# A change to a kernel

A Trainium2 kernel in raw Bass. Each change is traced through the code before it is run; then its result is given, and at the end why.

## The inputs

The reference program's inputs, by name, type and shape:

~~~text
x: float32 [3125, 64]
src: int32 [103125]
dst: int32 [103125]
edge_attr_8: float32 [103125, 8]
edge_type_16: int32 [103125]
L0_gnn_W1l: float32 [64, 64]
L0_gnn_b1l: float32 [64]
L0_gnn_W1r: float32 [64, 64]
L0_gnn_W2l: float32 [64, 64]
L0_gnn_b2l: float32 [64]
L0_gnn_W2r: float32 [64, 64]
L1_gnn_weight: float32 [16, 64, 64]
L2_gnn_W1: float32 [64, 64]
L2_gnn_a1s: float32 [64]
L2_gnn_a1d: float32 [64]
L2_gnn_b1: float32 [64]
L2_gnn_W2: float32 [64, 64]
L2_gnn_a2s: float32 [64]
L2_gnn_a2d: float32 [64]
L2_gnn_b2: float32 [64]
L2_gnn_W3: float32 [64, 64]
L2_gnn_a3s: float32 [64]
L2_gnn_a3d: float32 [64]
L2_gnn_b3: float32 [64]
L3_gnn_W_self1: float32 [64, 64]
L3_gnn_W_neigh1: float32 [64, 64]
L3_gnn_b1: float32 [64]
L3_gnn_gamma1: float32 [64]
L3_gnn_beta1: float32 [64]
L3_gnn_W_self2: float32 [64, 64]
L3_gnn_W_neigh2: float32 [64, 64]
L3_gnn_b2: float32 [64]
L3_gnn_gamma2: float32 [64]
L3_gnn_beta2: float32 [64]
~~~

## The kernel

This version passes the check below. Parts that the changes do not touch are left out, as marked.

~~~python
import concourse.bass as bass
from concourse import mybir
from contextlib import ExitStack
FP32 = mybir.dt.float32
FP16 = mybir.dt.float16
BF16 = mybir.dt.bfloat16
I32 = mybir.dt.int32
U32 = mybir.dt.uint32
ALU = mybir.AluOpType
ACT = mybir.ActivationFunctionType
AX = mybir.AxisListType
N = 3125
D = 64
E = 103125
P = 125
NT = N // P
NC = 5
TC = NT // NC
CW = N // NC
ET = 128
GT = 4
# ... lines 22 to 25 left out
SIX = 6
# ... lines 27 to 29 left out
W = 20
AW = N + W + (N + W) % 2
# ... lines 32 to 34 left out
OFFSETS = (0, 1, 4, 2, 3, 5)
# ... lines 36 to 39 left out
PAD_DST = 1 << 20
MAGIC = 12582912.0
LO_SCALE = 2048.0
LN_EPS = 1e-5
RING = 5
LATE_LOOPS = 10
SCHUNK = (5, 5, 5, 5, 3, 2)
# ... lines 47 to 52 stand in the diff
GC = len(GCHUNK)
GSTART = [sum(GCHUNK[:c]) for c in range(GC)]
assert sum(GCHUNK) == NT
LEVELS = 64
WINDOWS = LEVELS - 1
WINDOW_BITS = 208
LOW_BIT = 27
BF16_STEP = 128
FP32_STEP = float(1 << 23)
# ... lines 62 to 64 left out
MATS = ["L0_W1l", "L0_W1r", "L0_W2l", "L0_W2r", "G_W1", "G_W2", "G_W3", "S_neigh1", "S_self1", "S_neigh2", "S_self2"]
VECS = ["L0_b1", "L0_b2", "G_as1", "G_as2", "G_as3", "G_ad1", "G_ad2", "G_ad3", "G_b1", "G_b2", "G_b3",
        "S_b1", "S_gamma1", "S_beta1", "S_b2", "S_gamma2", "S_beta2"]
class Chain:
    def __init__(self, eng, sem):
        self.eng, self.sem, self.count = eng, sem, 0
    def __call__(self, ins):
        ins.then_inc(self.sem, 1)
        self.count += 1
        self.eng.wait_ge(self.sem, self.count)
        return ins
def gnn(nc, x_in, dst_groups, src_groups, src_tiles, dst_tiles, type_tiles, mats_in, vecs_in, rel_in, out):
    ctx = ExitStack()
    with ctx:
        names = set()
        def sem(name, scope=None):
            assert name not in names, name
            names.add(name)
            return (scope or ctx).enter_context(nc.semaphore(name))
        def sb(name, shape, dt, scope=None):
            return (scope or ctx).enter_context(nc.sbuf_tensor(name, shape, dt))
        adj_all = sb("adj", [128, NT, AW], FP16)
        adj = adj_all[0:P, :, :]
        x_sb = sb("x_sb", [P, NT, D], FP32)
        mats = sb("mats", [128, len(MATS), D], FP32)
        ident = sb("ident", [128, 128], FP32)
        ident16 = sb("ident16", [128, 128], FP16)
        ones = sb("ones", [128, 128], FP32)
# ... lines 93 to 96 left out
        psum = ctx.enter_context(nc.psum_tensor("psum", [128, 8, 512], FP32))
        def mat(name, rows=D):
            return mats[0:rows, MATS.index(name), :]
        def vec(name):
            return vecs[:, VECS.index(name) - 2, :]
        def vec0(name):
            return vecs0[:, VECS.index(name), :]
        def over_tiles(ap2, n=NT):
            return ap2.unsqueeze(1).to_broadcast([P, n, D])
# ... lines 106 to 137 left out
        s_sg, s_key, s_keys, s_nodes = (sem(n, prep_sems) for n in ("src_groups_in", "keys_ready", "keys_stored", "node_iota"))
        s_dg, s_ti, s_x, s_mats, s_mats2, s_vecs = (sem(n, prep_sems) for n in (
            "dst_groups_in", "edge_tiles_in", "x_in_done", "mats_in_done", "mats_twice_done", "vecs_in_done"))
        s_zeroed, s_zeroed2 = sem("adj_zeroed_by_pool", prep_sems), sem("adj_zeroed_by_act", prep_sems)
# ... lines 142 to 145 left out
        s_zero_dma = sem("adj_zeroed_by_dma", prep_sems)
        s_iota, s_ident, s_ident2 = sem("iota_ready", prep_sems), sem("ident_zeroed", prep_sems), sem("ident_ready", prep_sems)
        s_chain, s_diag, s_basebc, s_span, s_spanall = (sem(n, prep_sems) for n in (
            "prep_chain", "diag_ready", "base_broadcast", "span_ready", "span_over_partitions"))
        block = nc.Block()
# ... lines 151 to 172 left out
            def _(pool):
                pool.iota(iota_i[:, :], pattern=[[1, W * NT]], base=0, channel_multiplier=0).then_inc(s_iota, 1)
                pool.iota(node_i, pattern=[[P, NT]], base=KEY_BASE, channel_multiplier=1).then_inc(s_nodes, 1)
                pool.memset(ident[:, :], 0.0).then_inc(s_ident, 1)
                pool.memset(ones[:, :], 1.0).then_inc(s_ident2, 1)
                pool.memset(adj_words[:, 0:pool_words], 0.0).then_inc(s_zeroed, 1)
                pool.wait_ge(s_zeroed, 1)
                pool.wait_ge(s_ident, 1)
                pool.affine_select(out=ident[:, :], in_=ident[:, :], compare_op=ALU.not_equal, fill=1.0, base=0,
                                   pattern=[[-1, 128]], channel_multiplier=1).then_inc(s_ident2, 1)
                pool.wait_ge(s_span, 1)
                pool.partition_all_reduce(gstat[:, 3, 1:2], gstat[:, 3, 0:1], 128,
                                          bass.bass_isa.ReduceOp.max).then_inc(s_spanall, 1)
            @block.scalar
            def _(act):
                act.memzero(adj_words[:, act_from:]).then_inc(s_zeroed2, 1)
                act.wait_ge(s_zeroed2, 1)
            @block.tensor
            def _(pe):
                pe.wait_ge(s_ident2, 2)
                pe.wait_ge(s_diag, 2)
                pe.matmul(psum[:, 0, 0:256], ones[:, :], diag[:, :, :], start=True, stop=True).then_inc(s_basebc, 1)
# ... lines 195 to 244 left out
        s_bchain, s_hot, s_sq, s_src, s_used, s_outer, s_written = (sem(n, build_scope) for n in (
            "build_chain", "col_hots_ready", "squares_ready", "src_hots_ready", "hots_used", "outer_done", "window_written"))
        passes = nc.values_load(npass[0:1, 0:1], min_val=1, max_val=N // W + 1)
        with nc.Fori(0, passes):
            with nc.Block() as block:
                @block.sync
                def _(sp):
                    for loaded in (s_mats, s_mats2, s_vecs, s_x):
                        sp.wait_ge(loaded, 16)
# ... lines 254 to 287 left out
                def _(act):
                    def squares(g, at):
                        for t in range(ACT_TILES[at]):
                            last = act.activation(square[:, at, t, :], iota_h[:, 0:128], ACT.Square,
                                                  bias=lo_tab[:, bass.ds(g * GT + t, 1)])
                        last.then_inc(s_sq, 1)
                    def relus(g, at):
                        act.wait_ge(s_sq, g + 1)
                        act.activation(src_hot[:, at, 0:ACT_TILES[at], :], square[:, at, 0:ACT_TILES[at], :],
                                       ACT.Relu, bias=1.0, scale=-2.0).then_inc(s_src, 1)
# ... lines 298 to 325 left out
                def _(pe):
                    def group(g, at, first=False):
# ... lines 328 to 330 left out
                        sums = psum[:, at, 0:W * NT]
# ... lines 332 to 354 left out
        def layer_norm_relu(tag, h, tmp, loops=None, dmas=()):
            s_c, s_centred, s_squared, s_var, s_std = (sem(f"{tag}_ln_{n}") for n in ("chain", "centred", "squared", "var", "std"))
            with nc.Block() as block:
                if dmas:
                    s_moved = sem(tag + "_moved")
                    @block.sync
                    def _(sp):
                        for to, origin in dmas:
                            sp.dma_start(to, origin).then_inc(s_moved, 16)
                        sp.wait_ge(s_moved, 16 * len(dmas))
                if loops is not None:
                    s_loops = sem(tag + "_self_loops")
                    @block.gpsimd
                    def _(pool):
                        flat = adj[:, :, :].rearrange("p t n -> p (t n)")
                        with pool.Fori(0, loops) as t:
                            own = flat[:, bass.ds(t * (AW + P), P)]
                            pool.tensor_tensor(own, own, ident[0:P, 0:P], ALU.subtract).then_inc(s_loops, 1)
                        pool.wait_ge(s_loops, loops)
                chunks = [slice(c * TC, (c + 1) * TC) for c in range(NC)]
                @block.vector
                def _(dve):
                    v = nc.vector
                    link = Chain(dve, s_c)
                    link(v.tensor_reduce(stat[:, 0, :], x_sb[:, :, :], AX.X, ALU.add))
                    link(v.tensor_scalar(stat[:, 0, :], stat[:, 0, :], 1.0 / D, None, ALU.mult))
                    for tiles in chunks:
                        v.tensor_tensor(tmp[:, tiles, :], x_sb[:, tiles, :], over_features(stat[:, 0, tiles], TC), ALU.subtract)\
                            .then_inc(s_centred, 1)
                    for c, tiles in enumerate(chunks):
                        dve.wait_ge(s_squared, c + 1)
                        link(v.tensor_reduce(stat[:, 1, tiles], h[:, tiles, :], AX.X, ALU.add))
                    v.tensor_scalar(stat[:, 1, :], stat[:, 1, :], 1.0 / D, LN_EPS, ALU.mult, ALU.add).then_inc(s_var, 1)
                    dve.wait_ge(s_std, 1)
                    link(v.reciprocal(stat[:, 3, :], stat[:, 2, :]))
                    link(v.scalar_tensor_tensor(h, tmp, 0.0, over_features(stat[:, 3, :]), ALU.max, ALU.mult))
                @block.tensor
                def _(pe):
                    pe.wait_ge(s_var, 1)
                    keep_busy(pe, 8)
                @block.scalar
                def _(act):
                    for c, tiles in enumerate(chunks):
                        act.wait_ge(s_centred, c + 1)
# ... lines 399 to 409 stand in the diff
                .rearrange("p (t q) -> p t q", q=128)
            by_tile = lambda ap: ap.rearrange("p (t q) -> p t q", q=P)
            chunks = [slice(c * TC, (c + 1) * TC) for c in range(NC)]
            groups = [slice(a, a + n) for a, n in zip(SSTART, SCHUNK)]
            with nc.Block() as block:
                if loops is not None:
                    @block.gpsimd
                    def _(pool):
                        for t in range(NT - loops, NT):
                            own = adj[:, t, t * P:(t + 1) * P]
                            pool.tensor_tensor(own, own, ident[0:P, 0:P], ALU.subtract).then_inc(s_less, 1)
                        pool.wait_ge(s_less, loops)
                @block.vector
                def _(dve):
                    v = nc.vector
                    link = Chain(dve, s_c)
                    def join(c):
                        n = SCHUNK[c]
                        dve.wait_ge(s_out, c + 1)
                        v.scalar_tensor_tensor(by_tile(stack[0:D, c % 2, 0:n * P]), blocks(c % 2)[D:2 * D, 0:n, 0:P],
                                               1.0 / LO_SCALE, by_tile(high[:, c % 2, 0:n * P]), ALU.mult, ALU.add)\
                            .then_inc(s_rows, 1)
                    def read(c):
                        n, tiles = SCHUNK[c], groups[c]
                        dve.wait_ge(s_z, c + 1)
                        zc = z[:, tiles, :]
# ... lines 436 to 480 stand in the diff
                            act.wait_ge(s_z, c - 1)
                        act.activation(by_tile(stack[D:2 * D, c % 2, 0:n * P]), blocks(3)[0:D, 0:n, 0:P], ACT.Copy)\
                            .then_inc(s_self, 1)
                        act.wait_ge(s_agg, c + 1)
# ... lines 485 to 490 stand in the diff
                        n, first = SCHUNK[c], SSTART[c] * P
                        near = min(n, 4)
                        if steps.start == 0:
                            if c >= 2:
                                pe.wait_ge(s_rows, c - 1)
                            if loops is not None and SSTART[c] + n > NT - loops:
                                pe.wait_ge(s_less, SSTART[c] + n - (NT - loops))
                        o = blocks(c % 2)
                        for k in steps:
                            if c == 0 and k % TC == 0:
                                pe.wait_ge(s_split, k // TC + 1)
                            last = pe.matmul(o[:, 0:near, 0:P], parts[:, k, :], by_tile(adj[:, k, first:first + near * P]),
                                             start=(k == 0), stop=(k == NT - 1), skip_group_check=True)
                            if n > near:
                                last = pe.matmul(o[:, near, 0:P], parts[:, k, :], adj[:, k, first + near * P:first + n * P],
# ... lines 506 to 508 left out
                    def transposes(c):
                        if c >= 1:
                            pe.wait_ge(s_self, c)
                        if mean:
                            pe.wait_ge(s_count, (SSTART[c] + SCHUNK[c] - 1) // TC + 1)
                        for t in range(SCHUNK[c]):
                            last = pe.transpose(blocks(3)[0:D, t, 0:P], own_rows[:, SSTART[c] + t, :], ident[0:P, 0:P])
                        last.then_inc(s_t, 1)
                    def project(c):
                        pe.wait_ge(s_rows, c + 1)
                        pe.wait_ge(s_self, c + 1)
                        if c >= 2:
                            pe.wait_ge(s_zc, c - 1)
                        for t in range(SCHUNK[c]):
                            last = pe.matmul(psum[0:P, 4 + c % 2, t * D:(t + 1) * D], stack[:, c % 2, t * P:(t + 1) * P], w,
                                             start=True, stop=True)
                        last.then_inc(s_z, 1)
                    for c in range(SC):
                        turn_at = TURN_AT[c] if c else NT - 4
                        project_at = PROJECT_SAGE_AT[c]
                        for at in range(NT):
                            spmm(c, range(at, at + 1))
                            if at == turn_at:
# ... lines 532 to 538 stand in the diff
        with nc.Block() as block:
            @block.sync
            def _(sp):
                sp.dma_start(adj_saved, adj_tail).then_inc(s_spill, 16)
                for done in (s_sg, s_key, s_keys, s_nodes, s_dg, s_ti, s_x, s_mats, s_mats2, s_vecs, s_zeroed, s_zeroed2, s_zero_dma, s_iota,
                             s_ident, s_ident2, s_chain, s_diag, s_basebc, s_span, s_spanall):
                    sp.sem_clear(done)
        prep_sems.close()
        with ExitStack() as scope:
            h = sb("l0_h", [P, NT, D], FP32, scope)
            z = sb("l0_z", [P, NT, D], FP32, scope)
            stack = sb("l0_stack", [2 * D, 2, CW], FP32, scope)
            high = sb("l0_high", [D, 2, CW], FP32, scope)
            parts = sb("l0_parts", [P, NT, 2 * D], FP16, scope)
            layer_norm_relu("l0", h[:, :, :], z[:, :, :])
            def relu_and_squares(link, tiles):
                v, zc, hc = nc.vector, z[:, tiles, :], h[:, tiles, :]
# ... lines 556 to 558 left out
            sage_layer("l0a", h[:, :, :], stack, high, parts, None, z[:, :, :], vec0("L0_b1"), mat("L0_W1l", 2 * D),
                       False, after_chunk=relu_and_squares)
            s_c, s_nrm = sem("l0_norm_chain"), sem("l0_norm")
            with nc.Block() as block:
                @block.tensor
                def _(pe):
                    keep_busy(pe, 9)
                @block.vector
                def _(dve):
                    v = nc.vector
                    link = Chain(dve, s_c)
                    dve.wait_ge(s_nrm, 1)
                    link(v.tensor_scalar(stat[:, 1, :], stat[:, 1, :], 1e-12, None, ALU.max))
                    link(v.reciprocal(stat[:, 2, :], stat[:, 1, :]))
                    link(v.tensor_tensor(h[:, :, :], z[:, :, :], over_features(stat[:, 2, :]), ALU.mult))
                @block.scalar
                def _(act):
                    act.activation(stat[:, 1, :], stat[:, 0, :], ACT.Sqrt).then_inc(s_nrm, 1)
            sage_layer("l0b", h[:, :, :], stack, high, parts, None, z[:, :, :], vec0("L0_b2"), mat("L0_W2l", 2 * D),
                       False)
            add_residual(nc, sem("l0_residual"), x_sb, z)
# ... lines 580 to 607 left out
        s_moved, s_centred, s_squared, s_var, s_std, s_lc, s_norm, s_hp, s_hs, s_lp, s_table = (sem("l1_" + n) for n in (
            "x_saved", "ln_centred", "ln_squared", "ln_var", "ln_std", "ln_chain", "normalised", "high_parts", "h_scaled",
            "low_parts", "table_stored"))
        s_rel, s_relc, s_pz = (sem("l1_" + n) for n in ("weights_in", "weights_scaled", "zeroed_by_pool"))
# ... lines 612 to 614 left out
        chunks = [slice(c * TC, (c + 1) * TC) for c in range(NC)]
        cut = 112
        with nc.Block() as block:
            @block.sync
            def _(sp):
                sp.dma_start(x_saved, x_flat).then_inc(s_moved, 16)
                sp.dma_start(rel[0:D, :, :], rel_in).then_inc(s_rel, 16)
                sp.dma_start(rel[D:2 * D, :, :], rel_in).then_inc(s_rel, 16)
                for c, tiles in enumerate(chunks):
                    sp.wait_ge(s_lp, c + 1)
                    sp.dma_start(rows[0:cut, tiles, :], h_parts[0:cut, tiles, :]).then_inc(s_table, 16)
                    sp.dma_start(rows[cut:P, tiles, :], h_parts[cut:P, tiles, :]).then_inc(s_table, 16)
                sp.wait_ge(s_table, 32 * NC)
            @block.scalar
            def _(act):
                for c, tiles in enumerate(chunks):
                    act.wait_ge(s_centred, c + 1)
                    act.activation(h[:, tiles, :], tmp[:, tiles, :], ACT.Square).then_inc(s_squared, 1)
                act.wait_ge(s_var, 1)
                act.activation(stat[:, 2, :], stat[:, 1, :], ACT.Sqrt).then_inc(s_std, 1)
                act.wait_ge(s_rel, 32)
                act.activation(rel[D:2 * D, :, :], rel[D:2 * D, :, :], ACT.Copy, scale=1.0 / LO_SCALE).then_inc(s_relc, 1)
                act.wait_ge(s_moved, 16)
                for c, tiles in enumerate(chunks):
                    act.wait_ge(s_norm, c + 1)
                    act.activation(h_parts[:, tiles, 0:D], h[:, tiles, :], ACT.Copy).then_inc(s_hp, 1)
                    act.activation(tmp[:, tiles, :], h[:, tiles, :], ACT.Copy, scale=LO_SCALE).then_inc(s_hs, 1)
                act.wait_ge(s_relc, 1)
            @block.gpsimd
            def _(pool):
                pool.memset(aggT[:, :], 0.0).then_inc(s_pz, 1)
                pool.wait_ge(s_pz, 1)
# ... lines 647 to 680 left out
        s_gc, s_ix0, s_ix, s_tick, s_hot, s_asq, s_ahot, s_z, s_zs, s_sum, s_added, s_sel, s_selmm, s_picked, s_pT, s_turned = (
# ... lines 682 to 699 left out
        with nc.Fori(0, passes):
            with nc.Block() as block:
# ... lines 702 to 751 left out
                def _(act):
                    def square(j, pos):
                        slot = pos % 3
                        act.activation(hot[:, slot, 0, :], rf[:, :], ACT.Square, scale=-1.0,
                                       bias=col_tab[:, bass.ds(j * (SIX * GT) + OFFSETS[pos] * GT, 1)]).then_inc(s_asq, 1)
# ... lines 757 to 808 left out
                def _(pe):
                    def z(j, pos):
                        n = SIX * j + pos
                        slot, bank = pos % 3, pos % 2
# ... lines 813 to 875 left out
                def _(dve):
# ... lines 877 to 898 left out
                    def add_window(j, pos, base, half):
# ... lines 900 to 904 left out
                        v.tensor_tensor(win, win, psum[0:D, SUMS[half], pos * W:(pos + 1) * W], ALU.add).then_inc(s_added, 1)
# ... lines 906 to 967 left out
                    dve.wait_ge(s_added, G)
# ... lines 969 to 971 left out
            for eng, used in ((nc.sync, (s_gc, s_ix0, s_ix, s_tick, s_hot, s_asq)),
# ... lines 973 to 975 left out
                for done in used:
                    eng.sem_clear(done)
# ... lines 978 to 981 left out
        with ExitStack() as scope:
# ... lines 983 to 987 left out
            asd = sb("gat_scores", [P, 2, 2, NT], FP32, scope)
            node = sb("gat_node", [P, 7, NT], FP32, scope)
            levels = sb("gat_levels", [P, NT, LEVELS], BF16, scope)
            starts_i = sb("gat_window_starts_i", [P, WINDOWS], I32, scope)
            starts = sb("gat_window_starts", [P, WINDOWS], FP32, scope)
            rr = sb("gat_shifts", [P, 2, NT], FP32, scope)
            ext = sb("gat_ext", [P, 8], FP32, scope)
            attention(nc, sem, dict(
                inv_deg=inv_deg, adj=adj, psum=psum, ident=ident, x_sb=x_sb, x_flat=x_flat, aggT=aggT, vecs=vecs, deg=deg, stat=stat, ring=ring,
                hT=hT, asd=asd, node=node, rr=rr, ext=ext, wx=wx, levels=levels, starts_i=starts_i, starts=starts, adj_all=adj_all, keep_busy=keep_busy, over_features=over_features, feats=(hx, o_all),
                x_saved=x_saved, adj_saved=adj_saved, vecs_in=vecs_in[:, 2 * D:],
                x_kept=free[0:P, 0:2 * NT * D].bitcast(FP32).rearrange("p (t d) -> p t d", d=D),
                w=lambda layer: mat(f"G_W{layer + 1}"), w_all=mats[0:D, MATS.index("G_W1"):MATS.index("G_W3") + 1, :],
                bias_all=vecs[:, VECS.index("G_b1") - 2:VECS.index("G_b3") - 1, :], vec=vec))
        with ExitStack() as scope:
            h = sb("l3_h", [P, NT, D], FP32, scope)
            z = sb("l3_z", [P, NT, D], FP32, scope)
# ... lines 1005 to 1113 stand in the diff
    levels, starts_i, starts = b["levels"], b["starts_i"], b["starts"]
    codes = levels[:, :, 0:WINDOWS].bitcast(mybir.dt.int16)
    over_features = b["over_features"]
    a_unit, k_s, bits, m_log, neg_a_s, rsum, a_base = (node[:, k, :] for k in range(7))
    feats = b["feats"]
    h_in = feats[1][:, :, 0:D]
    ring_flat = ring[:, :, :].rearrange("p a b -> p (a b)")
# ... lines 1121 to 1134 left out
    chunks = [slice(c * TC, (c + 1) * TC) for c in range(NC)]
# ... lines 1136 to 1140 left out
    s = {n: sem("gat_" + n) for n in names}
    s_tail = {t: sem(f"gat_tail_back{t}") for t in range(TAIL, NT)}
# ... lines 1143 to 1156 left out
    def pair(bank, rows=P):
# ... lines 1158 to 1170 left out
    with nc.Block() as block:
        @block.sync
        def _(sp):
# ... lines 1174 to 1181 left out
            sp.wait_ge(s["x_added"], NC)
# ... lines 1183 to 1190 left out
        def _(dve):
            v = nc.vector
            def add_aggregate():
                link = Chain(dve, s["ln_chain"])
                for c, tiles in enumerate(chunks):
                    dve.wait_ge(s["agg_transposed"], c + 1)
                    part = psum[0:P, c % 2, 0:TC * D].rearrange("p (t d) -> p t d", d=D)
                    v.tensor_tensor(x_sb[:, tiles, :], x_kept[:, tiles, :], part, ALU.add).then_inc(s["x_added"], 1)
# ... lines 1199 to 1201 left out
            def layer_norm(link):
# ... lines 1203 to 1209 left out
                v.tensor_scalar(stat[:, 1, :], stat[:, 1, :], 1.0 / D, LN_EPS, ALU.mult, ALU.add).then_inc(s["ln_var"], 1)
# ... lines 1211 to 1222 left out
                    v.tensor_tensor(w_tmp, w, b["vec"](f"{name}{layer + 1}")[0:D], ALU.mult).then_inc(s["w_chain"], 1)
# ... lines 1224 to 1264 left out
            def degrees_in(g):
                sums = level_sums_of(g)[:, :, WINDOWS]
# ... lines 1267 to 1310 left out
            def absorb(g, i):
                layer, c = divmod(g, GC)
                tiles = tiles_of(c)
                count = GCHUNK[c]
# ... lines 1315 to 1455 left out
        def _(pe):
            def aggregate_back(c):
                if c >= 2:
                    pe.wait_ge(s["x_added"], c - 1)
                for t in range(TC):
                    at = c * CW + t * P
# ... lines 1462 to 1478 left out
            def level_sum(g, i):
# ... lines 1480 to 1487 left out
                at = (GSTART[c] + t) * P
# ... lines 1489 to 1492 left out
            def row(r, bank, c, done):
                for t in range(GCHUNK[c]):
                    at = GSTART[c] + t
# ... lines 1496 to 1505 left out
            def product(g, k):
# ... lines 1507 to 1514 left out
                sums, hx = pair(sums_of(g), D + 1), feats[layer % 2]
# ... lines 1516 to 1578 left out
def add_residual(nc, s_res, x_sb, z, width=D):
    with nc.Block() as block:
        @block.vector
        def _(dve):
            nc.vector.tensor_tensor(x_sb[:, :, :], x_sb[:, :, :], z[:, :, 0:width], ALU.add).then_inc(s_res, 1)
            dve.wait_ge(s_res, 1)
def kernel(**inputs):
# ... lines 1586 to 1593 left out
    def groups(v, pad):
# ... lines 1595 to 1597 left out
    mats = [a["L0_gnn_W1l"].T, a["L0_gnn_W1r"].T, a["L0_gnn_W2l"].T, a["L0_gnn_W2r"].T,
# ... lines 1599 to 1621 left out
~~~

## The check

Each version is built for the chip and then run in the instruction-level simulator with its race detector on. The run must end, and the outputs must be finite and agree with the reference within bounds. A version can fail by a data race, a semaphore race, a deadlock, NaN or inf, wrong values, a read of memory that it has not written, or a refusal by the build. The simulator fills memory that was never written with NaN and refuses most reads of bytes that still belong to an earlier tile.

## Change 1, to the kernel above

~~~diff
--- before.py
+++ after.py
@@ -47,6 +47,7 @@
 SC = len(SCHUNK)
 SSTART = [sum(SCHUNK[:c]) for c in range(SC)]
 assert sum(SCHUNK) == NT and max(SCHUNK) == TC
+BOUND_AT = 22
 TURN_AT, PROJECT_SAGE_AT = (5,) * (SC - 1) + (9,), (11,) * (SC - 1) + (20,)
 GCHUNK = [3, 6, 6, 6, 4]
 GWIDE = max(GCHUNK) * 125
@@ -399,11 +400,20 @@
                         act.activation(h[:, tiles, :], tmp[:, tiles, :], ACT.Square).then_inc(s_squared, 1)
                     act.wait_ge(s_var, 1)
                     act.activation(stat[:, 2, :], stat[:, 1, :], ACT.Sqrt).then_inc(s_std, 1)
-        def sage_layer(tag, h, stack, high, parts, scale, z, bias, w, mean, after_chunk=None, column_sums=None, loops=None):
+        REFERENCE, TOTALS = slice(0, D), slice(0, 2 * D)
+        def sage_layer(tag, h, stack, high, parts, affine, z, bias, w, mean, after_chunk=None, moments=None, loops=None):
             s_scaled, s_high, s_split, s_count, s_t, s_self, s_agg, s_out, s_rows, s_z, s_zc, s_c = (sem(f"{tag}_{n}") for n in (
                 "features_scaled", "high_parts_ready", "parts_ready", "features_counted", "transposed", "self_rows_ready",
                 "aggregated", "high_sums_out", "sums_joined", "projected", "projection_read", "sage_chain"))
-            s_sums = sem(f"{tag}_column_sums")
+            if affine is not None:
+                s_gained, s_bent = sem(f"{tag}_gained"), sem(f"{tag}_bent")
+            if moments is not None:
+                both, bn, shifted_bias = moments["both"], moments["bn"], moments["shifted_bias"]
+                s_sums, s_ref, s_squared, s_both, s_total, s_var, s_std = (sem(f"{tag}_{n}") for n in (
+                    "column_sums", "first_chunk_summed", "squared", "moments_by_chunk", "moments_summed", "variance", "deviation"))
+                bounds = moments["bounds"]
+                if bounds is not None:
+                    s_bound, s_col = sem(f"{tag}_bound"), sem(f"{tag}_bound_transposed")
             s_less = None if loops is None else sem(f"{tag}_loops_removed")
             own_rows = z if mean else h
             blocks = lambda half: psum[:, 2 * half:2 * half + 2, :].rearrange("p a b -> p (a b)")\
@@ -436,45 +446,107 @@
                         pa = psum[0:P, 4 + c % 2, 0:n * D].rearrange("p (t d) -> p t d", d=D)
                         if mean:
                             link(v.tensor_tensor(zc, pa, over_features(inv_deg[:, tiles], n), ALU.mult))
-                            v.tensor_tensor(zc, zc, over_tiles(bias, n), ALU.add).then_inc(s_zc, 1)
+                            v.tensor_tensor(zc, zc, over_tiles(bias if moments is None or c == 0 else shifted_bias, n), ALU.add)\
+                                .then_inc(s_zc, 1)
                         else:
                             v.tensor_tensor(zc, pa, over_tiles(bias, n), ALU.add).then_inc(s_zc, 1)
-                        if column_sums is not None:
+                        if moments is not None:
                             dve.wait_ge(s_zc, c + 1)
-                            v.tensor_reduce(column_sums[:, c, :], zc.rearrange("p t d -> p d t"), AX.X, ALU.add).then_inc(s_sums, 1)
+                            by_feature = zc.rearrange("p t d -> p d t")
+                            if c == 0:
+                                v.tensor_reduce(both[:, 0, 0, :], by_feature, AX.X, ALU.add).then_inc(s_sums, 1)
+                                dve.wait_ge(s_ref, 1)
+                                link(v.tensor_scalar(bn[:, 0, :], psum[0:P, 5, REFERENCE], 1.0 / (n * P), None, ALU.mult))
+                                link(v.tensor_tensor(shifted_bias, bias, bn[:, 0, :], ALU.subtract))
+                                link(v.tensor_tensor(zc, zc, over_tiles(bn[:, 0, :], n), ALU.subtract))
+                            v.tensor_reduce(both[:, c, 0, :], by_feature, AX.X, ALU.add).then_inc(s_sums, 1)
                         if after_chunk is not None:
                             dve.wait_ge(s_zc, c + 1)
                             after_chunk(link, tiles)
-                    for c, tiles in enumerate(chunks):
-                        if scale is None:
+                    def square_sums(c):
+                        dve.wait_ge(s_squared, c + 1)
+                        v.tensor_reduce(both[:, c, 1, :], h[:, groups[c], :].rearrange("p t d -> p d t"), AX.X, ALU.add)\
+                            .then_inc(s_both, 1)
+                    def low(c, scaled):
+                        tiles = chunks[c]
+                        dve.wait_ge(s_high, c + 1)
+                        v.scalar_tensor_tensor(parts[:, tiles, D:2 * D], parts[:, tiles, 0:D], -LO_SCALE, scaled[:, tiles, :],
+                                               ALU.mult, ALU.add).then_inc(s_split, 1)
+                    def gained(c):
+                        tiles = chunks[c]
+                        v.tensor_tensor(z[:, tiles, :], z[:, tiles, :], over_tiles(affine[0], TC), ALU.mult).then_inc(s_gained, 1)
+                    def moved(c):
+                        tiles = chunks[c]
+                        dve.wait_ge(s_gained, c + 1)
+                        v.tensor_tensor(z[:, tiles, :], z[:, tiles, :], over_tiles(affine[1], TC), ALU.add).then_inc(s_scaled, 1)
+                    def bent(c):
+                        zc = z[:, chunks[c], :]
+                        dve.wait_ge(s_scaled, c + 1)
+                        v.scalar_tensor_tensor(h[:, chunks[c], :], zc, 0.01, zc, ALU.mult, ALU.max).then_inc(s_bent, 1)
+                    if affine is None:
+                        for c, tiles in enumerate(chunks):
                             link(v.tensor_scalar(z[:, tiles, :], h[:, tiles, :], LO_SCALE, None, ALU.mult))
-                        else:
-                            v.scalar_tensor_tensor(z[:, tiles, :], h[:, tiles, :], LO_SCALE, over_tiles(scale, TC),
-                                                   ALU.mult, ALU.mult).then_inc(s_scaled, 1)
-                            dve.wait_ge(s_scaled, c + 1)
-                        dve.wait_ge(s_high, c + 1)
-                        v.scalar_tensor_tensor(parts[:, tiles, D:2 * D], parts[:, tiles, 0:D], -LO_SCALE, z[:, tiles, :],
-                                               ALU.mult, ALU.add).then_inc(s_split, 1)
+                            low(c, z)
+                    else:
+                        for c in range(NC):
+                            gained(c)
+                            moved(c)
+                            if c >= 1:
+                                low(c - 1, h)
+                            bent(c)
+                        low(NC - 1, h)
                     dve.wait_ge(s_split, NC)
                     if mean:
                         for tiles in chunks:
                             v.tensor_tensor(z[:, tiles, :], h[:, tiles, :], over_features(deg[:, tiles], TC), ALU.mult)\
                                 .then_inc(s_count, 1)
+                    if moments is not None and bounds is not None:
+                        gamma, beta, b0, b1 = moments["gamma"], moments["beta"], bounds["bound"][:, 0, :], bounds["bound"][:, 1, :]
+                        link(v.scalar_tensor_tensor(b0, gamma, -1.0, gamma, ALU.mult, ALU.max))
+                        link(v.scalar_tensor_tensor(b1, beta, -1.0, beta, ALU.mult, ALU.max))
+                        link(v.scalar_tensor_tensor(b0, b0, float(int(N ** 0.5) + 1), b1, ALU.mult, ALU.add))
+                        link(v.tensor_scalar(b0, b0, 1e-30, None, ALU.max))
+                        v.tensor_scalar(b1, b0, 1.0 / LO_SCALE, None, ALU.mult).then_inc(s_bound, 1)
+                        link(v.reciprocal(bn[:, 0, :], b0))
+                        link(v.tensor_scalar(bn[:, 0, :], bn[:, 0, :], LO_SCALE, None, ALU.mult))
+                        link(v.tensor_tensor(moments["gain"], gamma, bn[:, 0, :], ALU.mult))
+                        link(v.tensor_tensor(moments["offset"], beta, bn[:, 0, :], ALU.mult))
+                        dve.wait_ge(s_col, 1)
+                        link(v.tensor_copy(bounds["column"], psum[:, 5, 0:1]))
+                        link(v.tensor_scalar(bounds["w"], bounds["w"], bounds["column"], None, ALU.mult))
                     for c in range(SC):
                         join(c)
+                        if moments is not None and c >= 1:
+                            square_sums(c - 1)
                         read(c)
                     dve.wait_ge(s_zc, SC)
-                    if column_sums is not None:
-                        dve.wait_ge(s_sums, SC)
+                    if moments is not None:
+                        square_sums(SC - 1)
+                        mean_of, var_of, work = bn[:, 0, :], bn[:, 1, :], bn[:, 2, :]
+                        dve.wait_ge(s_total, 1)
+                        link(v.tensor_scalar(bn[:, 0:2, :].rearrange("p k d -> p (k d)"), psum[0:P, 7, TOTALS], 1.0 / N, None, ALU.mult))
+                        link(v.tensor_tensor(work, mean_of, mean_of, ALU.mult))
+                        link(v.tensor_tensor(var_of, var_of, work, ALU.subtract))
+                        v.tensor_scalar(var_of, var_of, 0.0, LN_EPS, ALU.max, ALU.add).then_inc(s_var, 1)
+                        dve.wait_ge(s_std, 1)
+                        link(v.reciprocal(work, work))
+                        link(v.tensor_tensor(moments["gain"], moments["gain"], work, ALU.mult))
+                        link(v.tensor_tensor(work, mean_of, moments["gain"], ALU.mult))
+                        link(v.tensor_tensor(moments["offset"], moments["offset"], work, ALU.subtract))
                 @block.scalar
                 def _(act):
                     for c, tiles in enumerate(chunks):
-                        if scale is None:
+                        if affine is None:
                             act.activation(parts[:, tiles, 0:D], h[:, tiles, :], ACT.Copy).then_inc(s_high, 1)
                         else:
-                            act.wait_ge(s_scaled, c + 1)
-                            act.activation(parts[:, tiles, 0:D], z[:, tiles, :], ACT.Copy,
+                            act.wait_ge(s_bent, c + 1)
+                            act.activation(parts[:, tiles, 0:D], h[:, tiles, :], ACT.Copy,
                                            scale=1.0 / LO_SCALE).then_inc(s_high, 1)
+                    def squares(c):
+                        if c == 0:
+                            act.wait_ge(s_sums, 2)
+                        act.wait_ge(s_zc, c + 1)
+                        act.activation(h[:, groups[c], :], z[:, groups[c], :], ACT.Square).then_inc(s_squared, 1)
                     for c, n in enumerate(SCHUNK):
                         act.wait_ge(s_t, c + 1)
                         if c >= 2:
@@ -485,6 +557,12 @@
                         if c >= 2:
                             act.wait_ge(s_rows, c - 1)
                         act.activation(by_tile(high[:, c % 2, 0:n * P]), blocks(c % 2)[0:D, 0:n, 0:P], ACT.Copy).then_inc(s_out, 1)
+                        if moments is not None and c >= 1:
+                            squares(c - 1)
+                    if moments is not None:
+                        squares(SC - 1)
+                        act.wait_ge(s_var, 1)
+                        act.activation(bn[:, 2, :], bn[:, 1, :], ACT.Sqrt).then_inc(s_std, 1)
                 @block.tensor
                 def _(pe):
                     def spmm(c, steps):
@@ -532,7 +610,24 @@
                                 transposes(c)
                             if at == project_at and c >= 1:
                                 project(c - 1)
+                            if moments is not None and at == BOUND_AT and c == 0 and bounds is not None:
+                                pe.wait_ge(s_bound, 1)
+                                pe.transpose(psum[:, 5, 0:P], bounds["bound"].rearrange("p k d -> p (k d)"), ident[0:P, 0:P])\
+                                    .then_inc(s_col, 1)
+                            if moments is not None and at == BOUND_AT and c == 1:
+                                pe.wait_ge(s_sums, 1)
+                                pe.matmul(psum[0:P, 5, REFERENCE], ones[0:P, 0:P], both[:, 0, 0, :], start=True, stop=True)\
+                                    .then_inc(s_ref, 1)
+                    def add_moments(c):
+                        pe.wait_ge(s_sums, c + 2)
+                        pe.wait_ge(s_both, c + 1)
+                        return pe.matmul(psum[0:P, 7, TOTALS], ones[0:P, 0:P], both[:, c, :, :].rearrange("p k d -> p (k d)"),
+                                         start=(c == 0), stop=(c == SC - 1))
                     project(SC - 1)
+                    if moments is not None:
+                        for c in range(SC):
+                            last = add_moments(c)
+                        last.then_inc(s_total, 1)
         adj_saved = nc.dram_tensor("adj_saved", [P, (NT - TAIL) * AW], FP16, kind="Internal").ap()
         adj_tail = adj[:, TAIL:NT, :].rearrange("p t n -> p (t n)")
         s_spill = sem("adj_tail_saved")
@@ -1005,109 +1100,60 @@
             stack = sb("l3_stack", [2 * D, 2, CW], FP32, scope)
             high = sb("l3_high", [D, 2, CW], FP32, scope)
             bn = sb("l3_bn", [P, 3, D], FP32, scope)
-            sums = sb("l3_sums", [P, SC, D], FP32, scope)
-            square_sums = sb("l3_square_sums", [P, NC, D], FP32, scope)
+            both = sb("l3_moments", [P, SC, 2, D], FP32, scope)
             bound = sb("l3_bound", [P, 2, D], FP32, scope)
-            inverse = sb("l3_inverse_bound", [P, D], FP32, scope)
-            bound_col = sb("l3_bound_col", [128, 2], FP32, scope)
-            def batch_norm_lrelu(tag, gamma, beta, last=False):
-                s_c, s_mean, s_centred, s_squared, s_sq, s_sumsq, s_var, s_std = (sem(f"{tag}_{n}") for n in (
-                    "bn_chain", "bn_mean", "bn_centred", "bn_squared", "bn_squares_summed", "bn_sum_squares", "bn_var", "bn_std"))
-                chunks = [slice(c * TC, (c + 1) * TC) for c in range(NC)]
-                if not last:
-                    s_bound, s_col = sem(f"{tag}_bound"), sem(f"{tag}_bound_transposed")
-                else:
-                    s_scaled, s_moved, s_final = (sem(f"{tag}_{n}") for n in ("bn_scaled", "bn_shifted", "bn_final"))
-                    s_added = sem("l3_residual")
-                    s_out = [sem(f"out_stored{c}") for c in range(NC)]
-                with nc.Block() as block:
-                    @block.tensor
-                    def _(pe):
-                        def over_nodes(bank, parts_of, count, ready, done):
-                            for c in range(count):
-                                if ready is not None:
-                                    pe.wait_ge(ready, c + 1)
-                                end = pe.matmul(psum[0:P, bank, 0:D], ones[0:P, 0:P], parts_of[:, c, :], start=(c == 0),
-                                                stop=(c == count - 1))
-                            end.then_inc(done, 1)
-                        over_nodes(4, sums, SC, None, s_mean)
-                        over_nodes(1, square_sums, NC, s_sq, s_sumsq)
-                        if not last:
-                            pe.wait_ge(s_bound, 1)
-                            pe.transpose(psum[:, 0, 0:P], bound[:, :, :].rearrange("p k d -> p (k d)"), ident[0:P, 0:P])\
-                                .then_inc(s_col, 1)
-                    @block.scalar
-                    def _(act):
-                        for c, tiles in enumerate(chunks):
-                            act.wait_ge(s_centred, c + 1)
-                            act.activation(h[:, tiles, :], z[:, tiles, :], ACT.Square).then_inc(s_squared, 1)
-                        act.wait_ge(s_var, 1)
-                        act.activation(bn[:, 2, :], bn[:, 1, :], ACT.Sqrt).then_inc(s_std, 1)
-                    if last:
-                        @block.gpsimd
-                        def _(pool):
-                            for c, tiles in enumerate(chunks):
-                                pool.wait_ge(s_final, c + 1)
-                                pool.tensor_tensor(x_sb[:, tiles, :], x_sb[:, tiles, :], h[:, tiles, :], ALU.add).then_inc(s_added, 1)
-                        @block.sync
-                        def _(sp):
-                            for c, tiles in enumerate(chunks):
-                                sp.wait_ge(s_added, c + 1)
-                                sp.dma_start(out[:, tiles, :], x_sb[:, tiles, :]).then_inc(s_out[c], 16)
-                            for c in range(NC):
-                                sp.wait_ge(s_out[c], 16)
-                    @block.vector
-                    def _(dve):
-                        v = nc.vector
-                        link = Chain(dve, s_c)
-                        dve.wait_ge(s_mean, 1)
-                        link(v.tensor_scalar(bn[:, 0, :], psum[0:P, 4, 0:D], 1.0 / N, None, ALU.mult))
-                        for tiles in chunks:
-                            v.tensor_tensor(z[:, tiles, :], z[:, tiles, :], over_tiles(bn[:, 0, :], TC), ALU.subtract)\
-                                .then_inc(s_centred, 1)
-                        for c, tiles in enumerate(chunks):
-                            dve.wait_ge(s_squared, c + 1)
-                            v.tensor_reduce(square_sums[:, c, :], h[:, tiles, :].rearrange("p t d -> p d t"), AX.X, ALU.add)\
-                                .then_inc(s_sq, 1)
-                        if not last:
-                            b0, b1 = bound[:, 0, :], bound[:, 1, :]
-                            link(v.scalar_tensor_tensor(b0, gamma, -1.0, gamma, ALU.mult, ALU.max))
-                            link(v.scalar_tensor_tensor(b1, beta, -1.0, beta, ALU.mult, ALU.max))
-                            link(v.scalar_tensor_tensor(b0, b0, float(int(N ** 0.5) + 1), b1, ALU.mult, ALU.add))
-                            link(v.tensor_scalar(b0, b0, 1e-30, None, ALU.max))
-                            v.tensor_copy(b1, b0).then_inc(s_bound, 1)
-                        dve.wait_ge(s_sumsq, 1)
-                        v.tensor_scalar(bn[:, 1, :], psum[0:P, 1, 0:D], 1.0 / N, LN_EPS, ALU.mult, ALU.add).then_inc(s_var, 1)
-                        if not last:
-                            link(v.reciprocal(inverse[:, :], b0))
-                            dve.wait_ge(s_col, 1)
-                            link(v.tensor_copy(bound_col[:, 0:1], psum[:, 0, 0:1]))
-                            w = mats[:, MATS.index("S_neigh2"), :]
-                            link(v.tensor_scalar(w[0:D], w[0:D], bound_col[0:D, 0:1], None, ALU.mult))
-                        dve.wait_ge(s_std, 1)
-                        link(v.reciprocal(bn[:, 0, :], bn[:, 2, :]))
-                        link(v.tensor_tensor(bn[:, 0, :], bn[:, 0, :], gamma, ALU.mult))
-                        if not last:
-                            link(v.tensor_tensor(z[:, :, :], z[:, :, :], over_tiles(bn[:, 0, :]), ALU.mult))
-                            link(v.tensor_tensor(z[:, :, :], z[:, :, :], over_tiles(beta), ALU.add))
-                            link(v.scalar_tensor_tensor(h[:, :, :], z[:, :, :], 0.01, z[:, :, :], ALU.mult, ALU.max))
-                        else:
-                            for c, tiles in enumerate(chunks):
-                                zc = z[:, tiles, :]
-                                v.tensor_tensor(zc, zc, over_tiles(bn[:, 0, :], TC), ALU.mult).then_inc(s_scaled, 1)
-                                dve.wait_ge(s_scaled, c + 1)
-                                v.tensor_tensor(zc, zc, over_tiles(beta, TC), ALU.add).then_inc(s_moved, 1)
-                                dve.wait_ge(s_moved, c + 1)
-                                v.scalar_tensor_tensor(h[:, tiles, :], zc, 0.01, zc, ALU.mult, ALU.max).then_inc(s_final, 1)
-                            dve.wait_ge(s_final, NC)
+            bound_col = sb("l3_bound_col", [128, 1], FP32, scope)
+            shifted_bias = sb("l3_shifted_bias", [P, D], FP32, scope)
+            affine = sb("l3_affine", [P, 2, D], FP32, scope)
             parts = sb("l3_parts", [P, NT, 2 * D], FP16, scope)
+            def moments_of(gain, offset, gamma, beta, bounds=None):
+                return dict(both=both, bn=bn, shifted_bias=shifted_bias[:, :], gain=gain, offset=offset, gamma=gamma, beta=beta,
+                            bounds=bounds)
             layer_norm_relu("l3", h[:, :, :], z[:, :, :], loops=NT - LATE_LOOPS)
-            sage_layer("l3a", h[:, :, :], stack, high, parts, None, z[:, :, :], vec("S_b1"), mat("S_neigh1", 2 * D),
-                       True, column_sums=sums, loops=LATE_LOOPS)
-            batch_norm_lrelu("l3a", vec("S_gamma1"), vec("S_beta1"))
-            sage_layer("l3b", h[:, :, :], stack, high, parts, inverse[:, :], z[:, :, :], vec("S_b2"), mat("S_neigh2", 2 * D),
-                       True, column_sums=sums)
-            batch_norm_lrelu("l3b", vec("S_gamma2"), vec("S_beta2"), last=True)
+            sage_layer("l3a", h[:, :, :], stack, high, parts, None, z[:, :, :], vec("S_b1"), mat("S_neigh1", 2 * D), True,
+                       moments=moments_of(affine[:, 0, :], affine[:, 1, :], vec("S_gamma1"), vec("S_beta1"), dict(
+                           bound=bound[:, :, :], column=bound_col[:, :], w=mat("S_neigh2", 2 * D))), loops=LATE_LOOPS)
+            sage_layer("l3b", h[:, :, :], stack, high, parts, (affine[:, 0, :], affine[:, 1, :]), z[:, :, :], vec("S_b2"),
+                       mat("S_neigh2", 2 * D), True, moments=moments_of(vec("S_gamma2"), vec("S_beta2"), None, None))
+            s_gained, s_moved, s_bent, s_added = (sem(f"l3_last_{n}") for n in ("gained", "moved", "bent", "residual"))
+            s_out = [sem(f"out_stored{c}") for c in range(NC)]
+            chunks = [slice(c * TC, (c + 1) * TC) for c in range(NC)]
+            with nc.Block() as block:
+                @block.vector
+                def _(dve):
+                    v = nc.vector
+                    def gained(c):
+                        zc = z[:, chunks[c], :]
+                        v.tensor_tensor(zc, zc, over_tiles(vec("S_gamma2"), TC), ALU.mult).then_inc(s_gained, 1)
+                    def moved(c):
+                        zc = z[:, chunks[c], :]
+                        dve.wait_ge(s_gained, c + 1)
+                        v.tensor_tensor(zc, zc, over_tiles(vec("S_beta2"), TC), ALU.add).then_inc(s_moved, 1)
+                    def bent(c):
+                        zc = z[:, chunks[c], :]
+                        dve.wait_ge(s_moved, c + 1)
+                        v.scalar_tensor_tensor(h[:, chunks[c], :], zc, 0.01, zc, ALU.mult, ALU.max).then_inc(s_bent, 1)
+                    def added(c):
+                        xc = x_sb[:, chunks[c], :]
+                        dve.wait_ge(s_bent, c + 1)
+                        v.tensor_tensor(xc, xc, h[:, chunks[c], :], ALU.add).then_inc(s_added, 1)
+                    for c in range(NC):
+                        gained(c)
+                        if c >= 1:
+                            bent(c - 1)
+                        moved(c)
+                        if c >= 1:
+                            added(c - 1)
+                    bent(NC - 1)
+                    added(NC - 1)
+                    dve.wait_ge(s_added, NC)
+                @block.sync
+                def _(sp):
+                    for c, tiles in enumerate(chunks):
+                        sp.wait_ge(s_added, c + 1)
+                        sp.dma_start(out[:, tiles, :], x_sb[:, tiles, :]).then_inc(s_out[c], 16)
+                    for c in range(NC):
+                        sp.wait_ge(s_out[c], 16)
 def attention(nc, sem, b):
     adj, psum, ident, x_sb, x_flat, aggT, vecs, deg, stat, ring, hT, asd, node, rr, ext, wx = (b[k] for k in (
         "adj", "psum", "ident", "x_sb", "x_flat", "aggT", "vecs", "deg", "stat", "ring", "hT", "asd", "node", "rr", "ext", "wx"))
~~~

### Trace

1. The diff, in order.
   - `BOUND_AT = 22` is new.
   - The `sage_layer` signature takes `affine` and `moments`. New semaphores are `s_gained`, `s_bent`, `s_ref`, `s_squared`, `s_both`, `s_total`, `s_var`, `s_std`, `s_bound`, `s_col`; `s_sums` is kept.
   - DVE: `read` gains a reference shift through `both`, `bn` and bank 5. New are `square_sums`, the affine pipeline on `z` and `h`, the bound computation, and the final statistics from bank 7.
   - ACT: parts are now copied from `h`; `squares` writes `h`; a Sqrt is added.
   - PE: a transpose and a matmul into bank 5, and `add_moments` into bank 7.
   - `batch_norm_lrelu` is removed; a final block applies gain and offset, adds the residual and stores.
   - Buffers: `both`, `affine`, `shifted_bias` come in; `sums`, `square_sums`, `inverse` go out.

2. Names and space. The old layers took 13+13+14+13 semaphores and the norms 10+17, so 80. Now it is 12+12+22+21 plus 4+5, so 76. Names such as `l3a_bound` existed only in the removed function, so the assert on `names` holds. Bytes per partition: 1536+1280+256+8 go and 3072+4+256+512 come, a growth of 764, which is small. In the l0 calls `bounds` is never bound, but every use is behind `moments is not None and`, which short-circuits.

3. Bound, l3a. `b0`, `b1` are linked up to the last `tensor_scalar(b1, ...)`, which raises `s_bound`. PE at c=0, step 22 waits for it, after `transposes(0)` at step 21 (`NT - 4`). Can this lock? DVE reaches `s_bound` after `s_split` and the `s_count` products, none of which need PE; PE then raises `s_col`, for which DVE waits before `join(0)`. No cycle. The transpose of [125, 128] fills [128, 125] of bank 5. Column 0 holds b0 on partitions 0..63 and b0/2048 on 64..127, all written. `tensor_copy` and the pointer scalar [128, 1] on `w` [128, 64] are legal on DVE. PE reads `bound` while `reciprocal` only reads b0, so nothing collides.

4. The reference, first trip. `project(0)` fills bank 4 in the c=1 loop at step 11. `read(0)` sums z to `both[:, 0, 0, :]` with `s_sums`=1. PE at c=1, step 22 waits `s_sums` 1 and writes bank 5 columns 0..63; DVE's column copy came before `join(0)`, so that bank is free. Between steps 11 and 22 PE waits for nothing later on DVE. After `s_ref` DVE makes `bn[:, 0, :]`, the shifted bias and the shifted z, each linked, then sums again into `both[:, 0, 0, :]`; PE's read ended with `s_ref`. `s_sums`=2.

5. Can `project(1)` overwrite bank 5 before DVE reads the reference? It runs in the c=2 loop at step 11 after `pe.wait_ge(s_rows, c + 1)`, i.e. 2. That second increment belongs to `join(1)`, which follows `read(0)` and its linked bank read on DVE. Closed.

6. Squares. For c=0 ACT waits `s_sums` 2, hence the shifted z; DVE issues no later write to that z group. At c=1 ACT raises `s_out`=2 before `squares(0)`, so `join(1)` is not held by it; `square_sums(0)` then waits `s_squared` 1. Middle trip c=3: `s_out`=4, then `squares(2)` waits `s_zc` 3, from `read(2)`, which needs `project(2)` at c=3, step 11, before that aggregation ends. DVE runs `join(3)`, `square_sums(2)`, `read(3)`. Last: `squares(4)` follows `s_out`=6; `squares(5)` waits `s_zc` 6, raised by `read(5)` after `project(5)`, before the final `square_sums(5)`. No wait faces backwards.

7. Does `squares` destroy an `h` still needed? With `mean`, `own_rows` is `z`, and `h` feeds only `parts` and the degree product. For tiles 20..22 (group 4) `transposes(4)` waits `s_count` 22//5+1 = 5, and s_t, s_self, s_z, s_zc lead from there to `squares(4)`. The DVE reads in `low` are covered by `dve.wait_ge(s_split, NC)`. Closed.

8. Totals. `add_moments(c)` waits `s_sums` c+2 and `s_both` c+1; last values are 7 and 6. Increments: 2 for chunk 0 plus 5, so 7; and 6 squares. Bank 7 belongs to `blocks(3)`, whose tile 4 lies there for 5-tile chunks. `project(5)` has waited `s_self` 6, so ACT has read it all and no transpose remains. The Trainium skill's PSUM page says that a first matmul with the start flag clears the bits of the bank in the quadrants written; no other group is open in bank 7, and the other five accumulate. DVE reads after `s_total`. The Sqrt and its users are joined by `s_var` and `s_std`.

9. Arithmetic. z is stored shifted by the first chunk's mean; later chunks use bias minus that mean, so all groups are shifted alike. `bn[:, 0:2, :]` gets sum/N and squares/N in the order `both` keeps; the variance is floored at 0. Gain becomes gamma·2048/bound/std, offset beta·2048/bound minus mean·gain. The leaky slope commutes with a positive factor, so `h` is true h·2048/bound. High parts at 1/2048 are h/bound, of magnitude at most 1; low is h minus 2048·high, and `join` divides it by 2048. The neighbour rows of `w` take bound; the self rows, fed from z = h·deg at scale 2048/bound, take bound/2048. Consistent. For l3b, gain and offset start as gamma2 and beta2 in `vecs`, with no factor, as the last block needs.

10. Affine pipeline, l3b. c=0: gained, moved, bent. c=1: gained(1), moved(1), `low(0, h)` waits `s_high` 1, which ACT raises after `s_bent` 1, already issued; then bent(1). The last `low(4, h)` comes after bent(4). Each in-place stage waits for the stage before, up to 5. Degree products overwrite z only after `s_split` 5, hence after every bent.

11. Final block. c=0: gained, moved. c=1: gained(1), bent(0) waits `s_moved` 1, moved(1), added(0) waits `s_bent` 1. It ends with bent(4), added(4); SP stores a chunk after `s_added` c+1 and waits 16 on its own semaphore. The removed waits guarded the removed norm; l3a's last statistics are linked before its block ends and before the next block starts.

12. Weighing. The riskiest access is bank 5, shared by the bound transpose, the reference and odd projections; `pe.wait_ge(s_rows, c + 1)` together with DVE's order closes it. Bank 7 is closed by the `s_self` wait in `project(5)`. No fault is found, so the forecast is that the check will be passed; what remains is the left-out lines around the PE loop.

Verdict before the run: it passes the check (chance of passing: 88 in 100).

### Result

The version passed the check. It also gave the right result on a Trainium2 chip.

## Why change 1 passed

A near version failed with a data race:

~~~text
PsumBankConflict: PSUM bank conflict (core 0): Activation READ(psum) and the earlier PE WRITE(psum) both use PSUM bank 7, partitions 0-31, and nothing orders them: the earlier instruction is PE instruction #7796 and engine Activation is only synchronized with PE instructions through #7793.
Prior Instruction I-12464 :  PE Matmult wait:S[l3a_bound]>=1 out=[dt.float32@psum_set+3840:[[4096, 128], [1, 125]]] in=[dt.float32@ident_set:[[128, 125], [1, 125]], dt.float32@l3_bound_set:[[128, 125], [1, 128]]] start_tensor_calc=True stop_tensor_calc=True is_transpose=True tile_size=(128, 128) tile_position=(0, 0)  update:S[l3a_bound_transposed]++1
[cut]
~~~

From that version to this one (the hunks that bear on the fault; 6 others are left out):

~~~diff
--- before.py
+++ after.py
@@ -457,5 +457,5 @@
                                 v.tensor_reduce(both[:, 0, 0, :], by_feature, AX.X, ALU.add).then_inc(s_sums, 1)
                                 dve.wait_ge(s_ref, 1)
-                                link(v.tensor_scalar(bn[:, 0, :], psum[0:P, 7, REFERENCE], 1.0 / (n * P), None, ALU.mult))
+                                link(v.tensor_scalar(bn[:, 0, :], psum[0:P, 5, REFERENCE], 1.0 / (n * P), None, ALU.mult))
                                 link(v.tensor_tensor(shifted_bias, bias, bn[:, 0, :], ALU.subtract))
                                 link(v.tensor_tensor(zc, zc, over_tiles(bn[:, 0, :], n), ALU.subtract))
@@ -511,5 +513,5 @@
                         link(v.tensor_tensor(moments["offset"], beta, bn[:, 0, :], ALU.mult))
                         dve.wait_ge(s_col, 1)
-                        link(v.tensor_copy(bounds["column"], psum[:, 7, 256:257]))
+                        link(v.tensor_copy(bounds["column"], psum[:, 5, 0:1]))
                         link(v.tensor_scalar(bounds["w"], bounds["w"], bounds["column"], None, ALU.mult))
                     for c in range(SC):
@@ -613,9 +613,9 @@
                             if moments is not None and at == BOUND_AT and c == 0 and bounds is not None:
                                 pe.wait_ge(s_bound, 1)
-                                pe.transpose(psum[:, 7, 256:256 + P], bounds["bound"].rearrange("p k d -> p (k d)"), ident[0:P, 0:P])\
+                                pe.transpose(psum[:, 5, 0:P], bounds["bound"].rearrange("p k d -> p (k d)"), ident[0:P, 0:P])\
                                     .then_inc(s_col, 1)
                             if moments is not None and at == BOUND_AT and c == 1:
                                 pe.wait_ge(s_sums, 1)
-                                pe.matmul(psum[0:P, 7, REFERENCE], ones[0:P, 0:P], both[:, 0, 0, :], start=True, stop=True)\
+                                pe.matmul(psum[0:P, 5, REFERENCE], ones[0:P, 0:P], both[:, 0, 0, :], start=True, stop=True)\
                                     .then_inc(s_ref, 1)
                     def add_moments(c):
~~~

The delicate place is the bound transpose, which PE issues one step after `transposes(0)` (step 22 against step 21). At that moment ACT may still be copying `blocks(3)[0:D, 0:n, 0:P]`, banks 6 and 7. Chunk 0 has five tiles and a bank holds four blocks of 128, so tile 4 lies in bank 7.

The line that keeps it right is `pe.transpose(psum[:, 5, 0:P], ...`. ACT reads only banks 0 to 3, 6 and 7 in this loop. Bank 5 is read by DVE alone: the column copy waits `s_col`, the reference read waits `s_ref`, and `project(1)` is held by `s_rows`, 2.

The near version wrote `psum[:, 7, 256:256 + P]`. The message names that transpose and an Activation read of bank 7. ACT is ordered only through #7793, likely the last of `transposes(0)`; two aggregation matmuls of step 22 then make the transpose #7796. Disjoint columns do not help: the Trainium skill's PSUM page and the message both count by bank and 32-partition quadrant. The near version's reference matmul, also in bank 7, likely met the same lack of order against chunk 1's copy (not run).

The trace in hindsight. The forecast was right. Steps 3 to 5 decided it: they follow bank 5 from the bound transpose through the column copy and the reference to `project(1)`, each by a printed wait. Step 8 is the other half, since it sees that tile 4 of `blocks(3)` lies in bank 7 and that ACT has finished there before the totals; step 3 does not set that ACT copy beside the transpose. Step 9's reading that rows 64 to 127 of `w` hold the self weights rests on left-out lines; the correct values in the simulator and on the chip support it. The pass also settles the pipeline and squares orderings of steps 6, 7 and 10 for the checked run.

To carry over. When a small matmul or transpose is slipped into a PE loop, list which engines may still read its PSUM bank at that step, counting tiles per bank, and find the wait that orders PE after them; other columns of the same bank give no protection.
